# A change to a kernel

A Trainium2 kernel in raw Bass. Each change is traced through the code before it is run; then its result is given, and at the end why.

## The inputs

From the reference program:

~~~python
kernel_name = 'mk_seq_preln_d1_jaxref_r4_7795d9'
~~~

The reference program's inputs, by name, type and shape:

~~~text
L0_attn_x: float32 [16, 512, 256]
L0_attn_mask: int32 [2, 512]
L0_attn_Wq: float32 [256, 256]
L0_attn_Wk: float32 [256, 256]
L0_attn_Wv: float32 [256, 256]
L0_attn_gq: float32 [16]
L0_attn_bq: float32 [16]
L0_attn_gk: float32 [16]
L0_attn_bk: float32 [16]
L0_attn_Wo: float32 [256, 256]
L0_attn_bo: float32 [256]
L0_ffn_w_ln1: float32 [256]
L0_ffn_Wq: float32 [256, 1024]
L0_ffn_Wkva: float32 [256, 64]
L0_ffn_Wkvb: float32 [32, 512]
L0_ffn_Wo: float32 [1024, 256]
L0_ffn_w_ln2: float32 [256]
L0_ffn_Wgate: float32 [256, 8]
L0_ffn_expert_bias: float32 [8]
L0_ffn_Wg: float32 [8, 256, 128]
L0_ffn_Wu: float32 [8, 256, 128]
L0_ffn_Wd: float32 [8, 128, 256]
L0_ffn_sWg: float32 [1, 256, 128]
L0_ffn_sWu: float32 [1, 256, 128]
L0_ffn_sWd: float32 [1, 128, 256]
~~~

## The kernel

This version passes the check below. Parts that the changes do not touch are left out, as marked.

~~~python
from contextlib import ExitStack
import numpy as np
import concourse.bass as bass
from concourse import mybir
F32 = mybir.dt.float32
F32R = mybir.dt.float32r
BF16 = mybir.dt.bfloat16
ALU = mybir.AluOpType
ACT = mybir.ActivationFunctionType
AX = mybir.AxisListType
P = 128
NB, L, C = 16, 512, 256
NT = L // P
KC = C // P
H = 16
D = C // H
HP = 32
G = 4
NG = H // G
M = 1
NM = G // M
SPLITS = 6
SD = SPLITS * D
R = 32
DK = 2 * R
E, I = 8, 128
NE = E + 1
EPS = 1e-5
UNITS = NG * NT
BLOCKS = NG * NT * (NT + 1) // 2
ACT_COPIES = (False,) * 7 + (True,) * 3
ACT_COPIES_LAST = (False,) * 7 + (True, False, True)
def acts(n):
    group = len(ACT_COPIES)
    return (ACT_COPIES if n < BLOCKS - group else ACT_COPIES_LAST)[n % group]
def act_count(n):
    return sum(acts(i) for i in range(n))
ACT_BLOCKS = act_count(BLOCKS)
DVE_BLOCKS = BLOCKS - ACT_BLOCKS
ORDER = (0, 1, 2, 3)
def tile_of(u):
    return ORDER[u % NT]
def first_block(u):
    return u // NT * NT * (NT + 1) // 2 + sum(j + 1 for j in ORDER[:u % NT])
class Signal:
    def __init__(self, sem, per_batch, before=0):
        self.sem, self.per_batch, self.before = sem, per_batch, before
    def at(self, b, n):
        return b * self.per_batch + (self.before + n)
def build(nc, t):
    ctx = ExitStack()
    with ctx:
        _build(nc, ctx, t)
def _build(nc, ctx, dram):
    base = (nc.sbuf_base + 63) // 64 * 64
    place = [base]
    def at(name, shape, dt, offset):
        return nc.alloc_sbuf_tensor_at(name, shape, dt, offset=offset)
    def size(shape, dt):
        n = 2 if dt == BF16 else 4
        for s in shape[1:]:
            n *= s
        return (n + 63) // 64 * 64
    def new(name, shape, dt):
        x = at(name, shape, dt, place[0])
        place[0] += size(shape, dt)
        return x
    wqkv = new("wqkv", [P, 2, KC, 3 * C], F32R)
    woa = new("woa", [P, 2, NG, C], F32R)
    wq2 = new("wq2", [P, 2, KC, H * DK], F32R)
    wkv = new("wkv", [P, 2, KC, 3 * R], F32R)
    wob = new("wob", [P, 2, NG, C], F32R)
# ... lines 73 to 79 left out
    sinq = new("sinq", [P, NT, R], F32)
    coskt = new("coskt", [P, L], F32)
    gam = new("gam", [P, 2, D], F32)
    bet = new("bet", [P, 2, D], F32)
# ... lines 84 to 134 left out
    stk = at("stk", [P, 2, 2 * H, SPLITS, D], BF16, o + 12288)
    kf = at("kf", [P, L], F32, o)
    ka = at("ka", [P, L], F32, o + 2048)
    kb = at("kb", [P, L], F32, o + 4096)
    qf = at("qf", [P, 2, 8, DK], F32, o + 8192)
    ta = at("ta", [P, 2, 8, R], F32, o + 12288)
    tb = at("tb", [P, 2, 8, R], F32, o + 14336)
    stq = at("stq", [P, 2, 8, 2, DK], F32R, o + 16384)
    va = new("va", [P, NT, H, HP], F32)
    khh = new("khh", [P, L], F32R)
    kll = new("kll", [P, L], F32R)
    vb = new("vb", [P, NT, R], F32)
    osb = new("osb", [P, L], F32)
# ... lines 148 to 156 left out
    r_wob = new("r_wob", [R, H, C], F32)
    r_wq2 = new("r_wq2", [P, KC, H, DK], F32)
    r_kva = new("r_kva", [P, KC, 3 * R], F32)
    r_wobf = new("r_wobf", [P, NG, C], F32)
# ... lines 161 to 166 left out
    scores = ctx.enter_context(nc.psum_tensor("scores", [P, 4, 512], F32))
    bank = [scores[:, i] for i in range(4)]
    bank += [ctx.enter_context(nc.psum_tensor(f"bank{i}", [P, 512], F32))[:, :] for i in range(4, 8)]
    def sem(name):
        return ctx.enter_context(nc.semaphore(name))
# ... lines 172 to 202 left out
    kv_psum = Signal(sem("kv_psum"), 1)
    kv_copied = Signal(sem("kv_copied"), 1)
    kf_ready = Signal(sem("kf_ready"), 1)
    khh_ready = Signal(sem("khh_ready"), 1)
    kll_ready = Signal(sem("kll_ready"), 1)
    vb_psum = Signal(sem("vb_psum"), 1)
    vb_ready = Signal(sem("vb_ready"), 1)
    q_psum = Signal(sem("q_psum"), 2 * NT)
    nope_ready = Signal(sem("nope_ready"), 2 * NT)
    rot_ready = Signal(sem("rot_ready"), 2 * NT)
    rope_ready = Signal(sem("rope_ready"), 2 * NT)
    qh_ready = Signal(sem("qh_ready"), 2 * NT)
    ql_ready = Signal(sem("ql_ready"), 2 * NT)
    qt_psum = Signal(sem("qt_psum"), 4 * NT)
    qt_act = Signal(sem("qt_act"), 2 * NT)
    qt_dve = Signal(sem("qt_dve"), 2 * NT)
    s_psum = Signal(sem("s_psum"), 2 * NM * UNITS)
    negmax_ready = Signal(sem("negmax_ready"), 2 * NM * UNITS)
    prob_ready = Signal(sem("prob_ready"), 2 * G * UNITS)
    probt_psum = Signal(sem("probt_psum"), 2 * BLOCKS)
    probt_act = Signal(sem("probt_act"), 2 * ACT_BLOCKS)
    probt_dve = Signal(sem("probt_dve"), 2 * DVE_BLOCKS)
    pv_done = Signal(sem("pv_done"), 2 * UNITS)
    rsum_ready = Signal(sem("rsum_ready"), 2 * NG)
    rexp_ready = Signal(sem("rexp_ready"), 2 * NG)
    rsumt_psum = Signal(sem("rsumt_psum"), 2 * NG)
    osb_ready = Signal(sem("osb_ready"), 2 * NG)
    onm_ready = Signal(sem("onm_ready"), 2 * NG)
    oth_ready = Signal(sem("oth_ready"), 2 * NG)
    otl_ready = Signal(sem("otl_ready"), 2 * NG)
    y_psum = Signal(sem("y_psum"), 2 * NT)
    y_added = Signal(sem("y_added"), 2 * NT)
    gatet_psum = Signal(sem("gatet_psum"), 1)
    gatet_copied = Signal(sem("gatet_copied"), 1)
    gate_psum = Signal(sem("gate_psum"), 1)
    logits_ready = Signal(sem("logits_ready"), 1)
    pexp_ready = Signal(sem("pexp_ready"), 1)
    gate_up_psum = Signal(sem("gate_up_psum"), NE)
    silu_ready = Signal(sem("silu_ready"), NE)
    hid_ready = Signal(sem("hid_ready"), NE)
    hidh_ready = Signal(sem("hidh_ready"), NE)
    hidl_ready = Signal(sem("hidl_ready"), NE)
    down_psum = Signal(sem("down_psum"), 2 * NE)
    down_added = Signal(sem("down_added"), NE, before=1)
    dve_passed, pe_passed, pool_passed = sem("dve_passed"), sem("pe_passed"), sem("pool_passed")
    dve_link = sem("dve_link")
    pool_link = sem("pool_link")
    act_link = sem("act_link")
    DVE_LINKS, POOL_LINKS, ACT_LINKS = 31, 16, 4
    block = ctx.enter_context(nc.Block())
    def settle(eng, passed):
        eng.sem_inc(passed, 1)
    class Chain:
        def __init__(self, eng, semaphore, per_batch):
            self.eng, self.sem, self.per_batch = eng, semaphore, per_batch
            self.b, self.n, self.before = 0, 0, None
        def start(self, b):
            if self.before is None:
                self.before = self.n
            self.b, self.n = b, 0
        def link(self, ins):
            self.n += 1
            ins.then_inc(self.sem, 1)
            self.eng.wait_ge(self.sem, self.b * self.per_batch + ((self.before or 0) + self.n))
        def end(self, last):
            assert self.n == self.per_batch - (self.before if last else 0), (self.n, self.per_batch)
    def block_copied(b, a, n):
        if acts(n):
            return probt_act.sem, probt_act.at(b, a * ACT_BLOCKS + act_count(n + 1))
        return probt_dve.sem, probt_dve.at(b, a * DVE_BLOCKS + n + 1 - act_count(n + 1))
    XT = (xth, xtl)
    KV_STEP = 2
    TOKEN_BANK = (2, 4, 4)
    TERMS = ((0, 0), (0, 1), (1, 0))
    SPLIT = ((r_woa, woa, 0), (r_d, wd, 0), (r_qkv, wqkv, 1), (r_wq2, wq2, 2), (r_kva, wkv, 3), (r_wobf, wob, 4),
             (r_gu, wgu, 5), (r_gate, wgate, 6))
    def flat(x):
        s = [f"d{i}" for i in range(len(x.shape) - 1)]
        return x.rearrange(f"p {' '.join(s)} -> p ({' '.join(s)})")
    n_raw = [0]
    @block.sync
    def _(sp):
        def load(dst, src):
            sp.dma_start(dst, src).then_inc(raw_loaded, 16)
            n_raw[0] += 16
        for n, name in enumerate(("wq1t", "wk1t", "wv1t")):
            load(r_qkv[:, :, n * C:(n + 1) * C], dram[name].rearrange("(k p) n -> p k n", p=P))
        load(r_wqt[:, :, :], dram["wq2_nope_t"].rearrange("h j c -> j h c"))
        load(r_kvbt[:, :, :], dram["wkvb_t"].rearrange("h j r -> j h r"))
        for k in range(KC):
            load(r_wqr[:, k], dram["wq2"][k * P:(k + 1) * P].rearrange("p (h d) -> p h d", h=H)[:, :, R:DK])
        load(r_kva[:, :, 0:DK], dram["wkva"].rearrange("(k p) n -> p k n", p=P))
        load(r_wob[:, :, :], dram["wo2"].rearrange("(h d) n -> d h n", h=H)[0:R])
        for name, n in (("w_ln1", 0), ("w_ln2", 1)):
            for k in range(KC):
                load(r_ln[:, n, k:k + 1], dram[name][k * P:(k + 1) * P].rearrange("(p o) -> p o", o=1))
        for n, name in enumerate(("g", "u")):
            for k in range(KC):
                rows = slice(k * P, (k + 1) * P)
                load(r_gu[:, 0, k, n * I:(n + 1) * I], dram["sw" + name][0, rows])
                load(r_gu[:, 1:NE, k, n * I:(n + 1) * I], dram["w" + name][:, rows].rearrange("e p i -> p e i"))
        load(r_d[:, 0], dram["swd"][0])
        load(r_d[:, 1:NE], dram["wd"].rearrange("e i c -> i e c"))
        load(r_gate[:, :, :], dram["wgate"].rearrange("(k p) e -> p k e", p=P))
        load(ident[:, :], dram["ident"])
        load(ident16[:, :], dram["ident16"])
        load(mask16[:, :], dram["mask16"])
        load(below[:, :, :], dram["below"].rearrange("(o e) f -> o e f", o=1).to_broadcast([P, E, E]))
        load(cosq[:, :, :], dram["cos"].rearrange("(t p) r -> p t r", p=P))
        load(sinq[:, :, :], dram["sin"].rearrange("(t p) r -> p t r", p=P))
        load(coskt[R:2 * R], dram["cos_t"])
        load(coskt[2 * R:3 * R], dram["sin_t"])
        for n, (g_, b_) in enumerate((("gq", "bq"), ("gk", "bk"))):
            load(gam[:, n], dram[g_].rearrange("(o d) -> o d", o=1).to_broadcast([P, D]))
# ... lines 317 to 333 left out
        sp.wait_ge(out_stored.sem, 16 * (NB + 1))
    @block.gpsimd
    def _(pool):
        chain = Chain(pool, pool_link, POOL_LINKS)
        nc.gpsimd.memset(r_woa[:, :, :], 0.0).then_inc(zeroed, 1)
        nc.gpsimd.memset(expo[:, :], -0.5)
        pool.wait_ge(weights_ready, len(SPLIT))
        nc.gpsimd.memset(va[:, :, :, :], 0.0).then_inc(va_zeroed, 1)
        pool.wait_ge(va_zeroed, 1)
        def root(b, stage, n, count):
            pool.wait_ge(var_ready.sem, var_ready.at(b, count))
            nc.gpsimd.tensor_tensor(rstd[:, stage, n], var[:, stage, n], expo[:, :], ALU.pow).then_inc(rstd_ready.sem, 1)
        def spread_sums(b, a):
            for g in range(NG):
                pool.wait_ge(rsum_ready.sem, rsum_ready.at(b, a * NG + g + 1))
                if g > 0:
                    pool.wait_ge(rsumt_psum.sem, rsumt_psum.at(b, a * NG + g))
                settle(pool, pool_passed)
                nc.gpsimd.tensor_copy(rexp[:, :, :, :], rsum[:, a, g * NT:(g + 1) * NT].unsqueeze(3).to_broadcast([P, NT, G, HP])).then_inc(rexp_ready.sem, 1)
                if g == NG - 1:
                    break
                pool.wait_ge(oth_ready.sem, oth_ready.at(b, a * NG + g + 1))
                nc.gpsimd.tensor_tensor(otl[:, g], onm[:, :], oth[:, g].bitcast(F32), ALU.subtract).then_inc(otl_ready.sem, 1)
        root(0, 0, 0, 1)
        def sequence(b, last):
            chain.start(b)
            pool.wait_ge(xn_ready.sem, xn_ready.at(b, NT))
            for t in range(NT):
                nc.gpsimd.tensor_tensor(x_in[:, t], x_in[:, t], bo[:, :], ALU.add).then_inc(xb_ready.sem, 1)
            for t in range(NT):
                s = t % 2
                pool.wait_ge(root_ready.sem, root_ready.at(b, t + 1))
                y, y2, w = rq[:, s, 0], rq[:, s, 1], rq[:, s, 2]
                chain.link(nc.gpsimd.tensor_tensor(y2, y, y, ALU.mult))
                chain.link(nc.gpsimd.tensor_tensor(w, y2, ssq[:, s], ALU.mult))
                settle(pool, pool_passed)
                chain.link(nc.gpsimd.tensor_scalar(y2, w, -0.5, 1.5, ALU.mult, ALU.add))
                if t >= 2:
                    pool.wait_ge(qn_ready.sem, qn_ready.at(b, t - 1))
                nc.gpsimd.tensor_tensor(rq[:, s, 3], y, y2, ALU.mult).then_inc(rq_ready.sem, 1)
                pool.wait_ge(qn_ready.sem, qn_ready.at(b, t + 1))
                v = qn[:, s].rearrange("p (w h d) -> p w h d", w=2, h=H)
                chain.link(nc.gpsimd.tensor_tensor(v, v, gam[:, :, :].unsqueeze(2).to_broadcast([P, 2, H, D]), ALU.mult))
                nc.gpsimd.tensor_tensor(v, v, bet[:, :, :].unsqueeze(2).to_broadcast([P, 2, H, D]), ALU.add).then_inc(qhat_ready.sem, 1)
            spread_sums(b, 0)
            root(b, 1, 1, 2)
            root(b, 1, 0, 3)
            for n in range(2 * NT):
                pool.wait_ge(rot_ready.sem, rot_ready.at(b, n + 1))
                if n >= 2:
                    pool.wait_ge(ql_ready.sem, ql_ready.at(b, n - 1))
                nc.gpsimd.tensor_tensor(qf[:, n % 2, :, R:DK], ta[:, n % 2], tb[:, n % 2], ALU.add).then_inc(rope_ready.sem, 1)
            spread_sums(b, 1)
            root(b, 2, 0, 4)
            if not last:
                root(b + 1, 0, 0, 1)
            chain.end(last)
        with pool.Fori(0, NB - 1) as b:
            sequence(b, last=False)
        sequence(NB - 1, last=True)
    @block.tensor
    def _(pe):
        mm = nc.tensor.matmul
        pe.wait_ge(raw_loaded, n_raw[0])
        for k in range(KC):
            for h in range(H):
                last = mm(bank[k][:, h * R:(h + 1) * R], r_wqt[:, h, k * P:(k + 1) * P], r_kvbt[:, h], start=True, stop=True)
        for g in range(NG):
            for q in range(G):
                h = g * G + q
                last = mm(bank[2 + g // 2][q * R:(q + 1) * R, (g % 2) * C:(g % 2 + 1) * C], r_kvbt[:, h], r_wob[:, h], start=True, stop=True)
        last.then_inc(folded_psum, 1)
        pe.wait_ge(weights_ready, len(SPLIT))
        pe.wait_ge(va_zeroed, 1)
        def transpose_tokens(b, stage):
            for t in range(NT):
                pe.wait_ge(xn_ready.sem, xn_ready.at(b, stage * NT + t + 1))
                for k in range(KC):
                    ins = nc.tensor.transpose(bank[TOKEN_BANK[stage] + k][:, t * P:(t + 1) * P], xn[:, t, k * P:(k + 1) * P], ident[:, :])
                    if t == NT - 1:
                        ins.then_inc(xt_psum.sem, 1)
        def hi_split(b, stage):
            pe.wait_ge(xth_ready.sem, xth_ready.at(b, (stage + 1) * KC))
        def lo_split(b, stage):
            pe.wait_ge(xtl_ready.sem, xtl_ready.at(b, (stage + 1) * KC))
        def project_qkv(b, t):
            for out, cols, done in ((bank[t][:, :], slice(0, 2 * C), qk_psum),
                                    (bank[4 + t][:, 0:C], slice(2 * C, 3 * C), v_psum)):
                if done is v_psum and t == 0:
                    pe.wait_ge(down_added.sem, down_added.at(b, 0))
                for m, (x_, w_) in enumerate(TERMS):
                    if t == 0 and m == 2:
                        lo_split(b, 0)
                    for k in range(KC):
                        ins = mm(out, XT[x_][:, k, t * P:(t + 1) * P], wqkv[:, w_, k, cols],
                                 start=m == 0 and k == 0, stop=m == 2 and k == KC - 1)
                ins.then_inc(done.sem, 1)
# ... lines 431 to 444 left out
        def score(b, a, u, part):
            g, j = u // NT, tile_of(u)
            n = (j + 1) * P
            for q in range(M * part, M * part + M):
# ... lines 449 to 453 left out
                else:
                    m = max(n, 2 * P)
                    tok = qt[:, h, j * P:(j + 1) * P]
                    mm(bank[q][:, 0:m], tok, khh[:, 0:m], start=True, stop=False)
                    mm(bank[q][:, 0:m], tok, kll[:, 0:m], start=False, stop=False)
                ins = mm(bank[q][:, n - P:n], ident16[:, :], mask16[:, :], start=False, stop=True)
            ins.then_inc(s_psum.sem, 1)
        def transpose_prob(b, a, u):
            j = tile_of(u)
            pe.wait_ge(prob_ready.sem, prob_ready.at(b, (a * UNITS + u + 1) * G))
            for i in range(j + 1):
                n = first_block(u) + i
                if n >= 2:
                    pe.wait_ge(*block_copied(b, a, n - 2))
                for q in range(G):
                    ins = nc.tensor.transpose(bank[4 + n % 2][:, q * P:(q + 1) * P], prob[:, u % 2, q, i * P:(i + 1) * P], ident[:, :])
                ins.then_inc(probt_psum.sem, 1)
        def weigh_values(b, a, u):
            g, j = u // NT, tile_of(u)
            if u % NT == 0 and g > 0:
                pe.wait_ge(osb_ready.sem, osb_ready.at(b, a * NG + g))
            for i in range(j + 1):
                pe.wait_ge(*block_copied(b, a, first_block(u) + i))
                for q in range(G):
                    val = va[:, i, g * G + q] if a == 0 else vb[:, i]
                    ins = mm(bank[6][q * HP:(q + 1) * HP, j * P:(j + 1) * P], val, probt[:, u % 2, i, q * P:(q + 1) * P],
                             start=i == 0, stop=i == j)
            ins.then_inc(pv_done.sem, 1)
        def transpose_sums(b, a, g):
            pe.wait_ge(rexp_ready.sem, rexp_ready.at(b, a * NG + g + 1))
            if g > 0:
                pe.wait_ge(onm_ready.sem, onm_ready.at(b, a * NG + g))
            for j in range(NT):
                ins = nc.tensor.transpose(bank[7][:, ORDER[j] * P:(ORDER[j] + 1) * P], rexp[:, j].rearrange("p q r -> p (q r)"), ident[:, :])
            ins.then_inc(rsumt_psum.sem, 1)
# ... lines 489 to 506 left out
        def project_out(b, a, g):
            w = (woa, wob)[a]
            pe.wait_ge(oth_ready.sem, oth_ready.at(b, a * NG + g + 1))
            pe.wait_ge(otl_ready.sem, otl_ready.at(b, a * NG + g + 1))
            for t in range(NT):
                for m, (x_, w_) in enumerate(TERMS):
                    ins = mm(bank[t][:, 0:C], (oth, otl)[x_][:, g, t * P:(t + 1) * P], w[:, w_, g],
                             start=m == 0 and g == 0, stop=m == 2 and g == NG - 1)
                if g == NG - 1:
                    ins.then_inc(y_psum.sem, 1)
        def project_kv(b):
            for m, (x_, w_) in enumerate(TERMS):
                for k in range(KC):
                    ins = mm(bank[6][0:3 * R, :], wkv[:, w_, k], XT[x_][:, k], start=m == 0 and k == 0, stop=m == 2 and k == KC - 1)
            ins.then_inc(kv_psum.sem, 1)
        def project_q(b, n):
            t, w = divmod(n, 2)
            if n >= 4:
                pe.wait_ge(nope_ready.sem, nope_ready.at(b, n - 3))
                pe.wait_ge(rot_ready.sem, rot_ready.at(b, n - 3))
            for m, (x_, w_) in enumerate(TERMS):
                if n == 0 and m == 2:
                    lo_split(b, 1)
                for k in range(KC):
                    ins = mm(bank[n % 4][:, :], XT[x_][:, k, t * P:(t + 1) * P], wq2[:, w_, k, w * 512:(w + 1) * 512],
                             start=m == 0 and k == 0, stop=m == 2 and k == KC - 1)
            ins.then_inc(q_psum.sem, 1)
        def transpose_q(b, n):
            pe.wait_ge(qh_ready.sem, qh_ready.at(b, n + 1))
            pe.wait_ge(ql_ready.sem, ql_ready.at(b, n + 1))
            for r in range(2):
                m = 2 * n + r
                if m >= 3:
                    copied = qt_dve if (m - 3) % 2 else qt_act
                    pe.wait_ge(copied.sem, copied.at(b, (m - 3) // 2 + 1))
                for i in range(4):
                    ins = nc.tensor.transpose(bank[(4, 5, 7)[m % 3]][:, i * P:(i + 1) * P],
                                              stq[:, n % 2, 4 * r + i].rearrange("p s d -> p (s d)").bitcast(F32), ident[:, :])
                ins.then_inc(qt_psum.sem, 1)
        def gate_up(b, e):
            s = e % 2
            if e == 1:
                pe.wait_ge(logits_ready.sem, logits_ready.at(b, 1))
            if e >= 2:
                pe.wait_ge(hid_ready.sem, hid_ready.at(b, e - 1))
            for w in range(2):
                for m, (x_, w_) in enumerate(TERMS):
                    for k in range(KC):
                        ins = mm(bank[2 * s + w][:, :], wgu[:, w_, e, k, w * I:(w + 1) * I], XT[x_][:, k],
                                 start=m == 0 and k == 0, stop=m == 2 and k == KC - 1)
            ins.then_inc(gate_up_psum.sem, 1)
        def down(b, e):
            s = e % 2
            pe.wait_ge(hidh_ready.sem, hidh_ready.at(b, e + 1))
            pe.wait_ge(hidl_ready.sem, hidl_ready.at(b, e + 1))
            if e >= 2:
                pe.wait_ge(down_added.sem, down_added.at(b, e - 1))
            for t in range(NT):
                for m, (x_, w_) in enumerate(TERMS):
                    ins = mm(bank[4 + 2 * s + t // 2][:, (t % 2) * C:(t % 2 + 1) * C], (hidh, hidl)[x_][:, s, t * P:(t + 1) * P],
                             wd[:, w_, e], start=m == 0, stop=m == 2)
                if t % 2:
                    ins.then_inc(down_psum.sem, 1)
        def sequence(b, last):
            hi_split(b, 0)
            for t in range(NT):
                project_qkv(b, t)
            for t in range(NT):
                transpose_stack(b, t)
            pe.wait_ge(stackt_act.sem, stackt_act.at(b, 2 * NT))
            pe.wait_ge(stackt_dve.sem, stackt_dve.at(b, 2 * NT))
            attend(b, 0)
            transpose_tokens(b, 1)
            hi_split(b, 1)
            for n in range(2 * NT):
                project_q(b, n)
                if n == KV_STEP:
                    project_kv(b)
                if n > 1:
                    transpose_q(b, n - 2)
                if n == KV_STEP + 3:
                    pe.wait_ge(kf_ready.sem, kf_ready.at(b, 1))
                    settle(pe, pe_passed)
                    for t in range(NT):
                        ins = nc.tensor.transpose(bank[6][:, t * R:(t + 1) * R], kf[0:R, t * P:(t + 1) * P], ident[0:R, 0:R])
                    ins.then_inc(vb_psum.sem, 1)
            transpose_q(b, 2 * NT - 2)
            transpose_q(b, 2 * NT - 1)
            pe.wait_ge(qt_act.sem, qt_act.at(b, 2 * NT))
            pe.wait_ge(qt_dve.sem, qt_dve.at(b, 2 * NT))
            pe.wait_ge(kll_ready.sem, kll_ready.at(b, 1))
            pe.wait_ge(vb_ready.sem, vb_ready.at(b, 1))
            attend(b, 1)
            transpose_tokens(b, 2)
            hi_split(b, 2)
            for m, (x_, w_) in enumerate(TERMS):
                if m == 2:
                    lo_split(b, 2)
                for k in range(KC):
                    ins = mm(bank[3][0:E, :], wgate[:, w_, k], XT[x_][:, k], start=m == 0 and k == 0, stop=m == 2 and k == KC - 1)
            ins.then_inc(gatet_psum.sem, 1)
            pe.wait_ge(gatet_copied.sem, gatet_copied.at(b, 1))
            settle(pe, pe_passed)
            for t in range(NT):
                ins = nc.tensor.transpose(bank[2][:, t * E:(t + 1) * E], lgt[0:E, t * P:(t + 1) * P], ident[0:E, 0:E])
            ins.then_inc(gate_psum.sem, 1)
            gate_up(b, 0)
            for e in range(NE):
                if e + 1 < NE:
                    gate_up(b, e + 1)
                elif not last:
                    transpose_tokens(b + 1, 0)
                down(b, e)
        transpose_tokens(0, 0)
        with pe.Fori(0, NB - 1) as b:
            sequence(b, last=False)
        sequence(NB - 1, last=True)
    @block.scalar
    def _(act):
        chain = Chain(act, act_link, ACT_LINKS)
        def copy(out, in_, **k):
            return nc.scalar.activation(out, in_, ACT.Copy, **k)
        act.wait_ge(raw_loaded, n_raw[0])
        for raw, w, gains in SPLIT:
            if gains:
                act.wait_ge(scaled, gains)
            copy(w[:, 0], raw[tuple([slice(None)] * len(raw.shape))]).then_inc(hi_ready, 1)
        act.preload_act_table_set("natural_log_exp_and_others")
        def split_tokens(b, stage):
            for k in range(KC):
                act.wait_ge(xt_psum.sem, xt_psum.at(b, stage * KC + k + 1))
                copy(xth[:, k], bank[TOKEN_BANK[stage] + k][:, :]).then_inc(xth_ready.sem, 1)
        def copy_stack(b, t):
            for quad in (0, 2):
                act.wait_ge(stackt_psum.sem, stackt_psum.at(b, 4 * t + quad + 1))
                copy(qkt[:, quad * 8:(quad + 1) * 8, t * P:(t + 1) * P],
                     bank[4 + quad].bitcast(BF16)[0:SD].rearrange("p (h t) -> p h t", h=8)).then_inc(stackt_act.sem, 1)
        def exps(b, a, u, part):
            j = tile_of(u)
            n = (j + 1) * P
            act.wait_ge(negmax_ready.sem, negmax_ready.at(b, (a * UNITS + u) * NM + part + 1))
            if u >= 2:
                act.wait_ge(probt_psum.sem, probt_psum.at(b, a * BLOCKS + first_block(u - 1)))
            for q in range(M * part, M * part + M):
                nc.scalar.activation(prob[:, u % 2, q, 0:n], bank[q][:, 0:n], ACT.Exp, bias=negmax[:, a, u, q:q + 1],
                                     accum_out=sums[:, a, u, q:q + 1]).then_inc(prob_ready.sem, 1)
        def copy_block(b, a, u, i):
            n = first_block(u) + i
            act.wait_ge(probt_psum.sem, probt_psum.at(b, a * BLOCKS + n + 1))
            if u >= 2:
                act.wait_ge(pv_done.sem, pv_done.at(b, a * UNITS + u - 1))
            copy(probt[:, u % 2, i], bank[4 + n % 2][:, :]).then_inc(probt_act.sem, 1)
        def copy_out(b, a, g):
            act.wait_ge(pv_done.sem, pv_done.at(b, a * UNITS + (g + 1) * NT))
            if g > 0:
                act.wait_ge(onm_ready.sem, onm_ready.at(b, a * NG + g))
            copy(osb[:, :], bank[6][:, :]).then_inc(osb_ready.sem, 1)
        def split_out(b, a, g):
            act.wait_ge(onm_ready.sem, onm_ready.at(b, a * NG + g + 1))
            copy(oth[:, g], onm[:, :]).then_inc(oth_ready.sem, 1)
        def attend(b, a):
            for u in range(UNITS + 1):
# ... lines 669 to 685 left out
        def sequence(b, last):
            chain.start(b)
            for step in range(NT + 3):
                t = step - 1
                if 0 <= t < NT:
                    s = t % 2
                    act.wait_ge(ssq_ready.sem, ssq_ready.at(b, t + 1))
                    chain.link(nc.scalar.activation(lnv[:, s], ssq[:, s], ACT.Ln))
                    if t >= 2:
                        act.wait_ge(rq_ready.sem, rq_ready.at(b, t - 1))
                    nc.scalar.activation(rq[:, s, 0], lnv[:, s], ACT.Exp, scale=-0.5).then_inc(root_ready.sem, 1)
                t = step
                if t < NT:
                    s = t % 2
                    act.wait_ge(qk_psum.sem, qk_psum.at(b, t + 1))
                    if t >= 2:
                        act.wait_ge(ssq_ready.sem, ssq_ready.at(b, t - 1))
                    nc.scalar.activation(sq[:, s], bank[t][:, :], ACT.Square).then_inc(sq_ready.sem, 1)
                    act.wait_ge(v_psum.sem, v_psum.at(b, t + 1))
                    copy(va[:, t, :, 0:D], bank[4 + t][:, 0:C].rearrange("p (h d) -> p h d", h=H)).then_inc(v_ready.sem, 1)
                t = step - 2
                if 0 <= t < NT:
                    s = t % 2
                    act.wait_ge(qhat_ready.sem, qhat_ready.at(b, t + 1))
                    if t >= 2:
                        act.wait_ge(stackt_psum.sem, stackt_psum.at(b, 4 * (t - 1)))
                    qv = qn[:, s, 0:C].rearrange("p (h o d) -> p h o d", h=H, o=1)
                    kv = qn[:, s, C:2 * C].rearrange("p (h o d) -> p h o d", h=H, o=1)
                    copy(stk[:, s, 0:H, 0:3], qv.to_broadcast([P, H, 3, D]))
                    copy(stk[:, s, H:2 * H, 0:4:3], kv.to_broadcast([P, H, 2, D]))
                    copy(stk[:, s, H:2 * H, 5], kv[:, :, 0]).then_inc(part1_ready.sem, 1)
                if step >= 3:
                    copy_stack(b, step - 3)
            attend(b, 0)
            split_tokens(b, 1)
            for n in range(2 * NT + 3):
                if n >= 3:
                    m = 2 * (n - 3)
                    act.wait_ge(qt_psum.sem, qt_psum.at(b, m + 1))
                    copy(qt[:, 4 * (m % 4):4 * (m % 4) + 4, (m // 4) * P:(m // 4 + 1) * P],
                         bank[(4, 5, 7)[m % 3]].rearrange("p (h t) -> p h t", h=4)).then_inc(qt_act.sem, 1)
                if n < 2 * NT:
                    s = n % 2
                    act.wait_ge(q_psum.sem, q_psum.at(b, n + 1))
                    if n >= 2:
                        act.wait_ge(ql_ready.sem, ql_ready.at(b, n - 1))
                    copy(qf[:, s, :, 0:R], bank[n % 4].rearrange("p (h d) -> p h d", h=8)[:, :, 0:R]).then_inc(nope_ready.sem, 1)
                if n == KV_STEP:
                    act.wait_ge(kv_psum.sem, kv_psum.at(b, 1))
                    copy(kf[0:R], bank[6][0:R]).then_inc(kv_copied.sem, 1)
                if n == KV_STEP + 1:
                    act.wait_ge(kf_ready.sem, kf_ready.at(b, 1))
                    copy(khh[0:DK], kf[0:DK])
                    copy(khh[DK:2 * DK], kf[0:DK]).then_inc(khh_ready.sem, 1)
                if n == KV_STEP + 4:
                    act.wait_ge(vb_psum.sem, vb_psum.at(b, 1))
                    copy(vb[:, :, :], bank[6][:, 0:NT * R].rearrange("p (t r) -> p t r", t=NT)).then_inc(vb_ready.sem, 1)
                if 1 <= n <= 2 * NT:
                    act.wait_ge(rope_ready.sem, rope_ready.at(b, n))
                    act.wait_ge(nope_ready.sem, nope_ready.at(b, n))
                    if n >= 3:
                        act.wait_ge(qt_psum.sem, qt_psum.at(b, 2 * (n - 2)))
                    copy(stq[:, (n - 1) % 2, :, 0], qf[:, (n - 1) % 2]).then_inc(qh_ready.sem, 1)
            attend(b, 1)
            split_tokens(b, 2)
            act.wait_ge(gatet_psum.sem, gatet_psum.at(b, 1))
            copy(lgt[0:E], bank[3][0:E, :]).then_inc(gatet_copied.sem, 1)
            act.wait_ge(logits_ready.sem, logits_ready.at(b, 1))
            nc.scalar.activation(pexp[:, :, :], lsh[:, :, :], ACT.Exp).then_inc(pexp_ready.sem, 1)
            for e in range(NE):
                s = e % 2
                act.wait_ge(gate_up_psum.sem, gate_up_psum.at(b, e + 1))
                nc.scalar.activation(sg[:, s], bank[2 * s][:, :], ACT.Silu).then_inc(silu_ready.sem, 1)
                act.wait_ge(hid_ready.sem, hid_ready.at(b, e + 1))
                if e >= 2:
                    act.wait_ge(down_psum.sem, down_psum.at(b, 2 * (e - 1)))
                copy(hidh[:, s], hid[:, s]).then_inc(hidh_ready.sem, 1)
            act.preload_act_table_set("natural_log_exp_and_others")
            if not last:
                split_tokens(b + 1, 0)
            chain.end(last)
        split_tokens(0, 0)
        with act.Fori(0, NB - 1) as b:
            sequence(b, last=False)
        sequence(NB - 1, last=True)
    @block.vector
    def _(dve):
        chain = Chain(dve, dve_link, DVE_LINKS)
        tt, ts, stt = nc.vector.tensor_tensor, nc.vector.tensor_scalar, nc.vector.scalar_tensor_tensor
        def scale(*ins):
            ins[-1].then_inc(scaled, 1)
# ... lines 777 to 781 left out
        for k in range(KC):
            v = r_qkv[:, k, 0:2 * C].rearrange("p (h d) -> p h d", d=D)
            ins = tt(v, v, r_sum[:, k].unsqueeze(2).to_broadcast([P, 2 * H, D]), ALU.subtract)
        scale(ins)
        dve.wait_ge(folded_psum, 1)
        for k in range(KC):
            gain = r_ln[:, 0, k:k + 1]
            ts(r_wq2[:, k, :, 0:R], bank[k].rearrange("p (h r) -> p h r", h=H), gain, DK ** -0.5, ALU.mult, ALU.mult)
            ins = ts(r_wq2[:, k, :, R:DK], r_wqr[:, k], gain, DK ** -0.5, ALU.mult, ALU.mult)
        scale(ins)
        for k in range(KC):
            ins = ts(r_kva[:, k, 0:DK], r_kva[:, k, 0:DK], r_ln[:, 0, k:k + 1], None, ALU.mult)
        ins.then_inc(centred, 1)
        dve.wait_ge(centred, 3)
        ts(r_kva[:, :, DK:DK + R:2], r_kva[:, :, R + 1:DK:2], -1.0, None, ALU.mult)
        scale(nc.vector.tensor_copy(r_kva[:, :, DK + 1:DK + R:2], r_kva[:, :, R:DK:2]))
        for g in range(NG):
            ins = nc.vector.tensor_copy(r_wobf[:, g], bank[2 + g // 2][:, (g % 2) * C:(g % 2 + 1) * C])
# ... lines 800 to 806 left out
        for n, (raw, w, _) in enumerate(SPLIT):
            dve.wait_ge(hi_ready, n + 1)
            raw_ = raw[tuple([slice(None)] * len(raw.shape))]
            tt(flat(w[:, 1]), flat(raw_), flat(w[:, 0]).bitcast(F32), ALU.subtract).then_inc(weights_ready, 1)
        def tile_stats(stage, src, t):
            return nc.vector.bn_stats(stats[:, stage, t], src[:, t])
        def moments(stage, last):
            chain.link(last)
            settle(dve, dve_passed)
            for t in range(NT):
                ins = nc.vector.bn_aggr(mv[:, stage, t], stats[:, stage, t])
            chain.link(ins)
        def split_tokens(b, stage):
            for k in range(KC):
                dve.wait_ge(xth_ready.sem, xth_ready.at(b, stage * KC + k + 1))
                tt(xtl[:, k], bank[TOKEN_BANK[stage] + k][:, :], xth[:, k].bitcast(F32), ALU.subtract).then_inc(xtl_ready.sem, 1)
        def copy_stack(b, t):
            for quad in (1, 3):
                dve.wait_ge(stackt_psum.sem, stackt_psum.at(b, 4 * t + quad + 1))
                nc.vector.tensor_copy(qkt[:, quad * 8:(quad + 1) * 8, t * P:(t + 1) * P],
                                      bank[4 + quad].bitcast(BF16)[0:SD].rearrange("p (h t) -> p h t", h=8)).then_inc(stackt_dve.sem, 1)
        def copy_q(b, n):
            m = 2 * n + 1
            dve.wait_ge(qt_psum.sem, qt_psum.at(b, m + 1))
            nc.vector.tensor_copy(qt[:, 4 * (m % 4):4 * (m % 4) + 4, (m // 4) * P:(m // 4 + 1) * P],
                                  bank[(4, 5, 7)[m % 3]].rearrange("p (h t) -> p h t", h=4)).then_inc(qt_dve.sem, 1)
        def maxima(b, a, u, part):
            n = (tile_of(u) + 1) * P
            dve.wait_ge(s_psum.sem, s_psum.at(b, (a * UNITS + u) * NM + part + 1))
            nc.vector.tensor_reduce(negmax[:, a, u, M * part:M * part + M], scores[:, M * part:M * part + M, 0:n], axis=AX.X,
                                    op=ALU.max, negate=True).then_inc(negmax_ready.sem, 1)
        def copy_block(b, a, u, i):
            n = first_block(u) + i
            dve.wait_ge(probt_psum.sem, probt_psum.at(b, a * BLOCKS + n + 1))
            if u >= 2:
                dve.wait_ge(pv_done.sem, pv_done.at(b, a * UNITS + u - 1))
            nc.vector.tensor_copy(probt[:, u % 2, i], bank[4 + n % 2][:, :]).then_inc(probt_dve.sem, 1)
        def invert_sums(b, a, g):
            dve.wait_ge(prob_ready.sem, prob_ready.at(b, (a * UNITS + (g + 1) * NT) * G))
            nc.vector.reciprocal(rsum[:, a, g * NT:(g + 1) * NT], sums[:, a, g * NT:(g + 1) * NT]).then_inc(rsum_ready.sem, 1)
        def normalise_out(b, a, g):
            dve.wait_ge(rsumt_psum.sem, rsumt_psum.at(b, a * NG + g + 1))
            dve.wait_ge(osb_ready.sem, osb_ready.at(b, a * NG + g + 1))
            if g > 0:
                dve.wait_ge(otl_ready.sem, otl_ready.at(b, a * NG + g))
            tt(onm[:, :], bank[7][:, :], osb[:, :], ALU.mult).then_inc(onm_ready.sem, 1)
        def attend(b, a):
# ... lines 854 to 867 left out
            dve.wait_ge(oth_ready.sem, oth_ready.at(b, (a + 1) * NG))
            tt(otl[:, NG - 1], onm[:, :], oth[:, NG - 1].bitcast(F32), ALU.subtract).then_inc(otl_ready.sem, 1)
        def add_out(b, a, to, residual):
            for t in range(NT + 1):
                if t < NT:
                    dve.wait_ge(y_psum.sem, y_psum.at(b, a * NT + t + 1))
                    tt(to[:, t], bank[t][:, 0:C], residual[:, t], ALU.add).then_inc(y_added.sem, 1)
                if t > 0:
                    dve.wait_ge(y_added.sem, y_added.at(b, a * NT + t))
                    ins = tile_stats(a + 1, to, t - 1)
            moments(a + 1, ins)
        def first_stats(b, t):
            if t == 0:
                dve.wait_ge(x_loaded.sem, x_loaded.at(b, 16))
            return tile_stats(0, x_in, t)
        def first_variance(b, ins):
            moments(0, ins)
            ts(var[:, 0, 0], mv[:, 0, :, 1], EPS, None, ALU.add).then_inc(var_ready.sem, 1)
        def first_norm(b, t):
            if t == 0:
                dve.wait_ge(rstd_ready.sem, rstd_ready.at(b, 1))
            ts(xn[:, t], x_in[:, t], mv[:, 0, t, 0:1], rstd[:, 0, 0, t:t + 1], ALU.subtract, ALU.mult).then_inc(xn_ready.sem, 1)
        def sequence(b, last):
            chain.start(b)
            for step in range(NT + 3):
                t = step
                if t < NT:
                    s = t % 2
                    dve.wait_ge(sq_ready.sem, sq_ready.at(b, t + 1))
                    chain.link(nc.vector.reduce_sum(ssq[:, s], sq[:, s].rearrange("p (h d) -> p h d", d=D), axis=AX.X))
                    ts(ssq[:, s], ssq[:, s], 1.0 / D, EPS, ALU.mult, ALU.add).then_inc(ssq_ready.sem, 1)
                t = step - 1
                if 0 <= t < NT:
# ... lines 901 to 904 left out
                t = step - 2
                if 0 <= t < NT:
                    s = t % 2
                    dve.wait_ge(part1_ready.sem, part1_ready.at(b, t + 1))
                    rv = res1[:, s].rearrange("p (h d) -> p h d", d=D)
                    chain.link(tt(rv, qn[:, s].rearrange("p (h d) -> p h d", d=D), stk[:, s, :, 0], ALU.subtract))
                    nc.vector.tensor_copy(stk[:, s, 0:H, 3:5], rv[:, 0:H].unsqueeze(2).to_broadcast([P, H, 2, D]))
                    chain.link(nc.vector.tensor_copy(stk[:, s, H:2 * H, 1:5:3], rv[:, H:2 * H].unsqueeze(2).to_broadcast([P, H, 2, D])))
                    tt(stk[:, s, 0:H, 5], rv[:, 0:H], stk[:, s, 0:H, 3], ALU.subtract)
                    tt(stk[:, s, H:2 * H, 2], rv[:, H:2 * H], stk[:, s, H:2 * H, 1], ALU.subtract).then_inc(stack_ready.sem, 1)
                if step >= 3:
                    copy_stack(b, step - 3)
            attend(b, 0)
            dve.wait_ge(xb_ready.sem, xb_ready.at(b, NT))
            dve.wait_ge(out_stored.sem, out_stored.at(b, 16))
            add_out(b, 0, x1, x_in)
            ts(var[:, 1, 1], mv[:, 1, :, 1], 1.0 + EPS, EPS * EPS, ALU.mult, ALU.add).then_inc(var_ready.sem, 1)
            ts(var[:, 1, 0], mv[:, 1, :, 1], EPS, None, ALU.add).then_inc(var_ready.sem, 1)
            dve.wait_ge(rstd_ready.sem, rstd_ready.at(b, 2))
            for t in range(NT):
                ts(xn[:, t], x1[:, t], mv[:, 1, t, 0:1], rstd[:, 1, 1, t:t + 1], ALU.subtract, ALU.mult).then_inc(xn_ready.sem, 1)
            dve.wait_ge(rstd_ready.sem, rstd_ready.at(b, 3))
            for t in range(NT):
                ts(xp[:, t], x1[:, t], mv[:, 1, t, 0:1], rstd[:, 1, 0, t:t + 1], ALU.subtract, ALU.mult)
            split_tokens(b, 1)
            for n in range(2 * NT + 3):
                if n >= 3:
                    copy_q(b, n - 3)
                if n < 2 * NT:
                    s, t = n % 2, n // 2
                    dve.wait_ge(nope_ready.sem, nope_ready.at(b, n + 1))
                    if n >= 2:
                        dve.wait_ge(rope_ready.sem, rope_ready.at(b, n - 1))
                    qv = bank[n % 4].rearrange("p (h d) -> p h d", h=8)
                    tt(ta[:, s], qv[:, :, R:DK], cosq[:, t:t + 1].to_broadcast([P, 8, R]), ALU.mult)
                    tt(tb[:, s, :, 0:R:2], qv[:, :, R + 1:DK:2], sinq[:, t:t + 1, 0:R:2].to_broadcast([P, 8, R // 2]), ALU.mult)
                    tt(tb[:, s, :, 1:R:2], qv[:, :, R:DK:2], sinq[:, t:t + 1, 1:R:2].to_broadcast([P, 8, R // 2]), ALU.mult).then_inc(rot_ready.sem, 1)
                if n == KV_STEP:
                    dve.wait_ge(kv_copied.sem, kv_copied.at(b, 1))
                    tt(ka[R:2 * R], bank[6][R:2 * R], coskt[R:2 * R], ALU.mult)
                    chain.link(tt(kb[R:2 * R], bank[6][2 * R:3 * R], coskt[2 * R:3 * R], ALU.mult))
                    tt(kf[R:2 * R], ka[R:2 * R], kb[R:2 * R], ALU.add).then_inc(kf_ready.sem, 1)
                if n == KV_STEP + 2:
                    dve.wait_ge(khh_ready.sem, khh_ready.at(b, 1))
                    tt(kll[0:DK], kf[0:DK], khh[0:DK].bitcast(F32), ALU.subtract)
                    tt(kll[DK:2 * DK], kf[0:DK], khh[0:DK].bitcast(F32), ALU.subtract).then_inc(kll_ready.sem, 1)
                if 1 <= n <= 2 * NT:
                    dve.wait_ge(qh_ready.sem, qh_ready.at(b, n))
                    s = (n - 1) % 2
                    tt(stq[:, s, :, 1], qf[:, s], stq[:, s, :, 0].bitcast(F32), ALU.subtract).then_inc(ql_ready.sem, 1)
            attend(b, 1)
            add_out(b, 1, xp, xp)
            chain.link(tt(var[:, 2, 0], mv[:, 2, :, 0], mv[:, 2, :, 0], ALU.mult))
            stt(var[:, 2, 0], var[:, 2, 0], EPS, mv[:, 2, :, 1], ALU.add, ALU.add).then_inc(var_ready.sem, 1)
            dve.wait_ge(rstd_ready.sem, rstd_ready.at(b, 4))
            for t in range(NT):
                ts(xn[:, t], xp[:, t], rstd[:, 2, 0, t:t + 1], None, ALU.mult).then_inc(xn_ready.sem, 1)
            split_tokens(b, 2)
            chain.link(tt(x1[:, :, :], x1[:, :, :], xp[:, :, :], ALU.add))
            dve.wait_ge(gate_psum.sem, gate_psum.at(b, 1))
            chain.link(tt(lg[:, :, :], bank[2][:, 0:NT * E].rearrange("p (t e) -> p t e", t=NT),
                          ebias[:, :].unsqueeze(1).to_broadcast([P, NT, E]), ALU.add))
            chain.link(nc.vector.tensor_reduce(lmax[:, :], lg[:, :, :], axis=AX.X, op=ALU.max, negate=True))
            tt(lsh[:, :, :], lg[:, :, :], lmax[:, :].unsqueeze(2).to_broadcast([P, NT, E]), ALU.add).then_inc(logits_ready.sem, 1)
            dve.wait_ge(pexp_ready.sem, pexp_ready.at(b, 1))
            other = pexp[:, :, :].unsqueeze(2).to_broadcast([P, NT, E, E])
            own = pexp[:, :, :].unsqueeze(3).to_broadcast([P, NT, E, E])
            tt(cmp1[:, :, :, :], other, own, ALU.is_gt)
            chain.link(tt(cmp2[:, :, :, :], other, own, ALU.is_equal))
            chain.link(tt(cmp2[:, :, :, :], cmp2[:, :, :, :], below[:, :, :].unsqueeze(1).to_broadcast([P, NT, E, E]), ALU.mult))
            chain.link(tt(cmp1[:, :, :, :], cmp1[:, :, :, :], cmp2[:, :, :, :], ALU.add))
            chain.link(nc.vector.reduce_sum(rank[:, :, :], cmp1[:, :, :, :], axis=AX.X))
            chain.link(stt(chosen[:, :, :], rank[:, :, :], 1.5, pexp[:, :, :], ALU.is_lt, ALU.mult))
            chain.link(nc.vector.reduce_sum(den[:, :], chosen[:, :, :], axis=AX.X))
            chain.link(nc.vector.reciprocal(rden[:, :], den[:, :]))
            chain.link(tt(comb[:, :, :], chosen[:, :, :], rden[:, :].unsqueeze(2).to_broadcast([P, NT, E]), ALU.mult))
            FIRST = 2
            for e in range(NE + 1):
                s = e % 2
                if e < NE:
                    dve.wait_ge(silu_ready.sem, silu_ready.at(b, e + 1))
                    tt(hid[:, s], bank[2 * s + 1][:, :], sg[:, s], ALU.mult).then_inc(hid_ready.sem, 1)
                    dve.wait_ge(hidh_ready.sem, hidh_ready.at(b, e + 1))
                    if e >= 2:
                        dve.wait_ge(down_psum.sem, down_psum.at(b, 2 * (e - 1)))
                    tt(hidl[:, s], hid[:, s], hidh[:, s].bitcast(F32), ALU.subtract).then_inc(hidl_ready.sem, 1)
                if e > 0:
                    if e > 1:
                        dve.wait_ge(down_added.sem, down_added.at(b, e - 1))
                    for half in range(2):
                        dve.wait_ge(down_psum.sem, down_psum.at(b, 2 * (e - 1) + half + 1))
                        for t in (2 * half, 2 * half + 1):
                            y = bank[4 + 2 * (1 - s) + half][:, (t % 2) * C:(t % 2 + 1) * C]
                            if e == 1:
                                ins = tt(x1[:, t], y, x1[:, t], ALU.add)
                            else:
                                ins = stt(x1[:, t], y, comb[:, t, e - 2:e - 1], x1[:, t], ALU.mult, ALU.add)
                    ins.then_inc(down_added.sem, 1)
                if not last:
# ... lines 1004 to 1025 left out
def kernel(**inputs):
# ... lines 1027 to 1037 left out
    arrays = {
# ... lines 1039 to 1041 left out
        "wq2": a["ffn_Wq"],
        "wq2_nope_t": f(a["ffn_Wq"].reshape(C, H, DK)[:, :, :R].transpose(1, 2, 0)),
        "wkva": a["ffn_Wkva"],
        "wkvb_t": f(a["ffn_Wkvb"].reshape(R, H, R).transpose(1, 2, 0)),
# ... lines 1046 to 1056 left out
    for name, v in arrays.items():
        dram[name] = nc.dram_tensor(f"in_{name}", v.shape, mybir.dt.from_np(v.dtype), kind="ExternalInput").ap()
    dram["x"] = dram["x_rows"].rearrange("(n l) c -> n l c", l=L)
    dram["out"] = nc.dram_tensor("out_rows", (NB * L, C), F32, kind="ExternalOutput").ap()
# ... lines 1061 to 1064 left out
~~~

## The check

Each version is built for the chip and then run in the instruction-level simulator with its race detector on. The run must end, and the outputs must be finite and agree with the reference within bounds. A version can fail by a data race, a semaphore race, a deadlock, NaN or inf, wrong values, a read of memory that it has not written, or a refusal by the build. The simulator fills memory that was never written with NaN and refuses most reads of bytes that still belong to an earlier tile.

## Change 1, to the kernel above

~~~diff
--- before.py
+++ after.py
@@ -248,7 +248,7 @@
     dve_link = sem("dve_link")
     pool_link = sem("pool_link")
     act_link = sem("act_link")
-    DVE_LINKS, POOL_LINKS, ACT_LINKS = 31, 16, 4
+    DVE_LINKS, POOL_LINKS, ACT_LINKS = 30, 17, 4
     block = ctx.enter_context(nc.Block())
     def settle(eng, passed):
         eng.sem_inc(passed, 1)
@@ -271,7 +271,7 @@
             return probt_act.sem, probt_act.at(b, a * ACT_BLOCKS + act_count(n + 1))
         return probt_dve.sem, probt_dve.at(b, a * DVE_BLOCKS + n + 1 - act_count(n + 1))
     XT = (xth, xtl)
-    KV_STEP = 2
+    KV_STEP = 1
     TOKEN_BANK = (2, 4, 4)
     TERMS = ((0, 0), (0, 1), (1, 0))
     SPLIT = ((r_woa, woa, 0), (r_d, wd, 0), (r_qkv, wqkv, 1), (r_wq2, wq2, 2), (r_kva, wkv, 3), (r_wobf, wob, 4),
@@ -383,6 +383,18 @@
                 if n >= 2:
                     pool.wait_ge(ql_ready.sem, ql_ready.at(b, n - 1))
                 nc.gpsimd.tensor_tensor(qf[:, n % 2, :, R:DK], ta[:, n % 2], tb[:, n % 2], ALU.add).then_inc(rope_ready.sem, 1)
+                if n == KV_STEP + 1:
+                    pool.wait_ge(kv_copied.sem, kv_copied.at(b, 1))
+                    nc.gpsimd.tensor_tensor(ka[R:2 * R], kf[R:2 * R], coskt[R:2 * R], ALU.mult)
+                if n == KV_STEP + 2:
+                    chain.link(nc.gpsimd.tensor_tensor(kb[R:2 * R], kf[2 * R:3 * R], coskt[2 * R:3 * R], ALU.mult))
+                if n == KV_STEP + 3:
+                    nc.gpsimd.tensor_tensor(kf[R:2 * R], ka[R:2 * R], kb[R:2 * R], ALU.add).then_inc(kf_ready.sem, 1)
+                if n == KV_STEP + 5:
+                    pool.wait_ge(khh_ready.sem, khh_ready.at(b, 1))
+                    nc.gpsimd.tensor_tensor(kll[0:DK], kf[0:DK], khh[0:DK].bitcast(F32), ALU.subtract)
+                if n == KV_STEP + 6:
+                    nc.gpsimd.tensor_tensor(kll[DK:2 * DK], kf[0:DK], khh[0:DK].bitcast(F32), ALU.subtract).then_inc(kll_ready.sem, 1)
             spread_sums(b, 1)
             root(b, 2, 0, 4)
             if not last:
@@ -585,7 +597,7 @@
                 if n > 1:
                     transpose_q(b, n - 2)
                 if n == KV_STEP + 3:
-                    pe.wait_ge(kf_ready.sem, kf_ready.at(b, 1))
+                    pe.wait_ge(kv_copied.sem, kv_copied.at(b, 1))
                     settle(pe, pe_passed)
                     for t in range(NT):
                         ins = nc.tensor.transpose(bank[6][:, t * R:(t + 1) * R], kf[0:R, t * P:(t + 1) * P], ident[0:R, 0:R])
@@ -732,8 +744,8 @@
                     copy(qf[:, s, :, 0:R], bank[n % 4].rearrange("p (h d) -> p h d", h=8)[:, :, 0:R]).then_inc(nope_ready.sem, 1)
                 if n == KV_STEP:
                     act.wait_ge(kv_psum.sem, kv_psum.at(b, 1))
-                    copy(kf[0:R], bank[6][0:R]).then_inc(kv_copied.sem, 1)
-                if n == KV_STEP + 1:
+                    copy(kf[0:3 * R], bank[6][0:3 * R]).then_inc(kv_copied.sem, 1)
+                if n == KV_STEP + 4:
                     act.wait_ge(kf_ready.sem, kf_ready.at(b, 1))
                     copy(khh[0:DK], kf[0:DK])
                     copy(khh[DK:2 * DK], kf[0:DK]).then_inc(khh_ready.sem, 1)
@@ -939,15 +951,6 @@
                     tt(ta[:, s], qv[:, :, R:DK], cosq[:, t:t + 1].to_broadcast([P, 8, R]), ALU.mult)
                     tt(tb[:, s, :, 0:R:2], qv[:, :, R + 1:DK:2], sinq[:, t:t + 1, 0:R:2].to_broadcast([P, 8, R // 2]), ALU.mult)
                     tt(tb[:, s, :, 1:R:2], qv[:, :, R:DK:2], sinq[:, t:t + 1, 1:R:2].to_broadcast([P, 8, R // 2]), ALU.mult).then_inc(rot_ready.sem, 1)
-                if n == KV_STEP:
-                    dve.wait_ge(kv_copied.sem, kv_copied.at(b, 1))
-                    tt(ka[R:2 * R], bank[6][R:2 * R], coskt[R:2 * R], ALU.mult)
-                    chain.link(tt(kb[R:2 * R], bank[6][2 * R:3 * R], coskt[2 * R:3 * R], ALU.mult))
-                    tt(kf[R:2 * R], ka[R:2 * R], kb[R:2 * R], ALU.add).then_inc(kf_ready.sem, 1)
-                if n == KV_STEP + 2:
-                    dve.wait_ge(khh_ready.sem, khh_ready.at(b, 1))
-                    tt(kll[0:DK], kf[0:DK], khh[0:DK].bitcast(F32), ALU.subtract)
-                    tt(kll[DK:2 * DK], kf[0:DK], khh[0:DK].bitcast(F32), ALU.subtract).then_inc(kll_ready.sem, 1)
                 if 1 <= n <= 2 * NT:
                     dve.wait_ge(qh_ready.sem, qh_ready.at(b, n))
                     s = (n - 1) % 2
~~~

### Trace

**1. Hunks.**
- Link counts: DVE 31→30, Pool 16→17 (`dve_link`, `pool_link`).
- `KV_STEP` 2→1: moves `project_kv` (bank 6), the `vb` transposes and the ScalarE copies.
- Pool gains five `tensor_tensor`: `ka[32:64]` (n=2), `kb[32:64]` (n=3, linked), `kf[32:64]` (n=4, `kf_ready`), `kll[0:64]` (n=6), `kll[64:128]` (n=7, `kll_ready`).
- PE at n=4 waits on `kv_copied`, not `kf_ready`.
- ScalarE copies `bank[6][0:96]` to `kf[0:96]` at n=1; the `khh` copies move to n=5.
- The DVE key blocks go, with their waits on `kv_copied` and `khh_ready` and one link.

**2. Do the link counts meet the assert in `Chain.end`?** Pool: 4 links per t, times 4, plus `kb` gives 17. DVE printed links before the change: 4+8 in the step loop, 2+2 in `add_out`, 1 for `kb`, 1 `var`, 1 `x1`, 2 for `lg`/`lmax`, 8 for the gating: 29. With 2 from `first_variance` of the next batch, called in left-out lines, that is 31. One removed leaves 30. The Pool link at n=3 waits for `17b+17`, the batch's last increment.

**3. Is `project_kv` at n=1 too early?** It reads `xth` after `hi_split(b, 1)` and `xtl` after `lo_split(b, 1)`, which runs in `project_q` at `n == 0 and m == 2`. Bank 6 was last read by `copy_out`. That is followed by `osb_ready`, `normalise_out`, the `xn_ready` of stage 1 and `transpose_tokens(b, 1)`. Stage 1 tokens use banks 4 and 5, and `transpose_q` uses 4, 5, 7. Bank 6 is free.

**4. Bank 6 in the loop.** PE writes (`kv_psum`), ScalarE reads 96 partitions (`kv_copied`), PE transposes into it at n=4, ScalarE reads at n=5 after `vb_psum`. The earlier `kf_ready` wait covered the DVE reads of bank 6. Those reads are gone, so the only reader is the copy that carries `.then_inc(kv_copied.sem, 1)`, and PE waits on exactly that. The transposes read `kf[0:R]`, written by the same copy. Pool's write to `kf[R:2 * R]` is on partitions 32–63, disjoint from 0–31.

**5. Who writes each new read?** `kf[32:64]` and `kf[64:96]`: the widened copy; `project_kv` fills `bank[6][0:3 * R, :]` over all 512 columns. `coskt[R:2 * R]` and `coskt[2 * R:3 * R]`: the two loads, which complete before `weights_ready`, on which Pool waits. `kf` is `[P, L]` fp32, 2048 bytes at `o`, ending where `ka` starts, so partitions 64–95 lie inside it. The fp32 copy keeps the values, and the products equal those of the removed lines.

**6. Legality on Pool.** All operands are in SBUF, so the no-PSUM rule is met. Both inputs of each instruction share a start partition: 32/32, 64/64, 32/32, 0/0, 0/0. Two outputs shift: `kb` from 64–95 to 32–63, the second `kll` from 0–63 to 64–127. The Trainium skill, GPSIMD Engine Reference, describes each core as serving its own 16 partitions and does not say whether a shifted output or an F32R output is refused. Every start is a multiple of 32. The printed lines give no ground for a refusal, and the question stays open as a residual risk.

**7. Ordering inside Pool.** The same page warns that consecutive Pool instructions are not a barrier between cores, while each core works in order.
- `ka` (no increment) reads `kf[32:64]` and writes the same partitions. The n=4 add reads `ka[32:64]` and overwrites `kf[32:64]`, again unshifted. Between them stands the wait of `chain.link` on `kb`, an instruction issued later than `ka` that completes only when all eight cores are done.
- `kb` is the cross-partition write. The link waits on its own completion before anything later issues, which is the wait the warning demands.
- `kll[0:DK]` reads `kf[0:64]` after `khh_ready`. ScalarE raised that after `kf_ready`, so Pool's own write to `kf[32:64]` has landed. `khh[0:DK]` comes from the first of two ScalarE copies on a FIFO queue, the second carrying the increment.
- The two `kll` writes cover disjoint partitions and only read `kf` and `khh`. PE's wait on `kll_ready` is tied to the later one.
- The neighbouring rope adds touch `qf`, `ta`, `tb` at `o + 8192` and above, clear of `kf`, `ka`, `kb` (`o` to `o + 6144`).

**8. Can the new waits close a cycle?** Values for b=0.
- ScalarE n=1 waits `kv_psum` 1. PE reaches `project_kv` with no wait on later ScalarE work.
- Pool n=2: `rot_ready` 3, `ql_ready` 1, then `kv_copied` 1, already raised at ScalarE n=1.
- Pool n=4: `rot_ready` 5 needs DVE n=4, which needs `nope_ready` 5 (ScalarE n=4) and `rope_ready` 3. `ql_ready` 3 comes from DVE n=3. Then `kf_ready` rises.
- ScalarE n=5: `qt_psum` 5 from `transpose_q(b, 2)` at PE n=4; `q_psum` 6 after the `vb` transposes, which need only `kv_copied`; `ql_ready` 4; then `kf_ready`. None of Pool's conditions up to n=4 needs ScalarE past n=4.
- Pool n=6 waits `khh_ready` after `rope_ready` 7; ScalarE raised it at n=5, needing nothing from Pool past n=4.
- Pool n=7: `KV_STEP + 6` = 7 lies in `range(8)`, so `kll_ready` is emitted. ScalarE's n=5 lies in `range(11)`.

Every edge points to an earlier trip. `kv_psum`, `kv_copied`, `kf_ready`, `khh_ready` and `kll_ready` still have one increment per batch from one engine, so b=15 waits for 16.

**9. What went with the removed DVE waits?** After the `kv_copied` and `khh_ready` waits DVE touches `qf`, `stq`, `ta`, `tb`, `qt` and banks 0–5 and 7, each behind its own wait (`qh_ready`, `nope_ready`, `rope_ready`, `qt_psum`). PE's end-of-loop wait on `qt_dve` at 8 covers DVE progress that `kll_ready` used to imply.

**10. Aliases and the next batch.** The other tensors placed at `o` are in left-out lines. On entry, the new writes follow `kv_psum`, which follows PE's waits on `xth_ready` and `xtl_ready` of stage 1, later than the first attention on ScalarE and DVE. On exit, `kf` stays live until Pool n=7. PE waits on `kll_ready` before `attend(b, 1)`, and the printed `maxima` and `exps` hang on `s_psum` and `negmax_ready`. `kll` and `khh` of batch b−1 were read by scores that precede this batch's `kv_psum` in matmul order.

**11. Weighing.** No race, cycle, count mismatch or unwritten read follows from the printed lines. The residual risks are a build refusal of the shifted Pool outputs, then the detector's treatment of `ka` and `kll[0:DK]`, which carry no increment. The riskiest new access is the n=4 add overwriting `kf[R:2 * R]`, closed by `chain.link` on the `kb` instruction. The forecast is a pass.

Verdict before the run: it passes the check (chance of passing: 74 in 100).

### Result

The version failed with a data race.

~~~text
RaceCondition: Serialization hazard (Pool instruction with Q7 core 2 reading SBUF partitions 32-47 then Pool instruction with Q7 core 0 reading SBUF partitions 32-47): the earlier instruction is Pool instruction #50 and engine Pool is only synchronized with Pool instructions through #48 when the current instruction issues; two Q7 cores both reading, or both writing, the same 16 SBUF partitions at the same time can corrupt data and hang the Pool engine (seen on trn2 hardware). Make the Pool engine wait for the earlier instruction's completion before it issues the current one.
Earlier instruction:
I-384 :  PL TensorTensor wait:S[ql_ready]>=R[Pool_tmp_345] out=[dt.float32@qf_114_set+32:[[1024, 128], [64, 8], [1, 32]]] in=[dt.float32@ta_115_set:[[512, 128], [1, 256]], dt.float32@tb_116_set:[[512, 128], [1, 256]]] op=AluOpType.add  update:S[rope_ready]++1
Current instruction:
I-388 :  PL TensorTensor wait:S[kv_copied]>=R[Pool_tmp_385] out=[dt.float32@ka_112_set+16384:[[512, 32], [1, 512]]] in=[dt.float32@kf_111_set+16384:[[512, 32], [1, 512]], dt.float32@coskt_62_set+16384:[[512, 32], [1, 512]]] op=AluOpType.mult 
~~~

## Trying a fix

Pool #50 (I-384) is the rope add at n=2: over 128 partitions, core 2 reads partitions 32-47 of `ta`/`tb`. The current I-388 is the `ka` product, whose operands start at partition 32, so core 0 reads them. Pool is synchronized only through #48; the `kv_copied` wait does not cover #50. The inserted `ka` line set this off. The same slip stands where `ka` meets rope n=3, rope n=3 meets `kb` (reads 64-95), rope n=4 meets the `kf` add, that add meets rope n=5, and rope n=7 meets `kll[DK:2 * DK]`. A repair that keeps these instructions where they stand on Pool must have a completion wait or an explicit drain between each shifted instruction and the 128-partition Pool instructions on both sides of it. `rope_ready` and `kf_ready` already mark completions; `ka` needs a link, making 18. The link after `kb` and the score chain after `kll_ready` cover the rest.

~~~diff
--- before.py
+++ after.py
@@ -249,5 +249,5 @@
     pool_link = sem("pool_link")
     act_link = sem("act_link")
-    DVE_LINKS, POOL_LINKS, ACT_LINKS = 30, 17, 4
+    DVE_LINKS, POOL_LINKS, ACT_LINKS = 30, 18, 4
     block = ctx.enter_context(nc.Block())
     def settle(eng, passed):
@@ -386,13 +386,18 @@
                 if n == KV_STEP + 1:
                     pool.wait_ge(kv_copied.sem, kv_copied.at(b, 1))
-                    nc.gpsimd.tensor_tensor(ka[R:2 * R], kf[R:2 * R], coskt[R:2 * R], ALU.mult)
+                    pool.wait_ge(rope_ready.sem, rope_ready.at(b, n + 1))
+                    chain.link(nc.gpsimd.tensor_tensor(ka[R:2 * R], kf[R:2 * R], coskt[R:2 * R], ALU.mult))
                 if n == KV_STEP + 2:
+                    pool.wait_ge(rope_ready.sem, rope_ready.at(b, n + 1))
                     chain.link(nc.gpsimd.tensor_tensor(kb[R:2 * R], kf[2 * R:3 * R], coskt[2 * R:3 * R], ALU.mult))
                 if n == KV_STEP + 3:
+                    pool.wait_ge(rope_ready.sem, rope_ready.at(b, n + 1))
                     nc.gpsimd.tensor_tensor(kf[R:2 * R], ka[R:2 * R], kb[R:2 * R], ALU.add).then_inc(kf_ready.sem, 1)
+                    pool.wait_ge(kf_ready.sem, kf_ready.at(b, 1))
                 if n == KV_STEP + 5:
                     pool.wait_ge(khh_ready.sem, khh_ready.at(b, 1))
                     nc.gpsimd.tensor_tensor(kll[0:DK], kf[0:DK], khh[0:DK].bitcast(F32), ALU.subtract)
                 if n == KV_STEP + 6:
+                    pool.wait_ge(rope_ready.sem, rope_ready.at(b, n + 1))
                     nc.gpsimd.tensor_tensor(kll[DK:2 * DK], kf[0:DK], khh[0:DK].bitcast(F32), ALU.subtract).then_inc(kll_ready.sem, 1)
             spread_sums(b, 1)
~~~

Each shifted Pool instruction now issues after the preceding rope add has completed, and each following rope add issues after the shifted one. The new waits count only Pool's own earlier increments, so they close no cycle. Links per batch are 16 for the four tiles plus `ka` and `kb`, which is 18. The remaining risk is a fault hidden behind the first, in the left-out aliases of `kf` or in a semaphore order. A pass is likelier than not. Chance of passing: 80 in 100.

The patched version passed the check.

The run confirms that the waits and the link together clear the reported pair and any later one; no wait was tested alone, and the patched version was not run on a chip. The patch cures the fault: each wait is for a completion that the core rule needs. It gives up overlap between the rope adds and the shifted instructions on Pool, and keeps the key work there. No other printed place needs mending.

## Why change 1 failed

The rule comes from the message: two Q7 cores must not both read, or both write, the same 16 partitions at once, whatever the bytes. Before the change each printed Pool instruction spanned `[:, ...]`, so a partition kept one core. On trn2 such a meeting has been seen to corrupt data and hang the engine, as the message says; whether the cores meet depends on timing.

The trace in hindsight. Step 7 visited the pair and dismissed it: "The neighbouring rope adds touch `qf`, `ta`, `tb` at `o + 8192` and above, clear of `kf`, `ka`, `kb`". It assumed that disjoint bytes make neighbouring Pool instructions independent, and that an instruction on partitions 32–63 runs on those partitions' native cores. The fixed map of cores to partitions that steps 6 and 7 relied on is false: cores are counted from the operand's start partition, so "unshifted" operands gave no safety against the 128-partition adds. Its account of `kb` has the same gap: the link orders what follows `kb`, while the n=3 rope add before it stays unordered. The printed code showed that `ka[R:2 * R]` is the first printed Pool instruction not starting at partition 0, and that no wait on `rope_ready` separates it from the add before it.

Step 8's "Every edge points to an earlier trip" is too broad: by its own list Pool n=4 waits on DVE n=4, which waits on ScalarE n=4. Those edges close no cycle, so its conclusion holds. Step 11 ranked the n=4 add as riskiest; the fault comes at n=2. Its statements that no race follows from the printed lines and that the link on `kb` closes the n=4 add are false too: that add also meets the rope adds at n=4 and n=5. Of its residual risks, the shifted outputs remain in the patched version and build. `ka` is linked there, and `kll[0:DK]` passes without an increment of its own. The link counts of step 2 (29 + 2, 16 + 1) recount correctly.

To carry over. When a change adds a Pool instruction whose operands start at another partition than its Pool neighbours' and share partitions with them, check for a completion wait before it and after it, even where the tensors are disjoint and both only read.
